# A change to a kernel

A Trainium2 kernel in raw Bass. Each change is traced through the code before it is run; then its result is given, and at the end why.

## The inputs

From the reference program:

~~~python
kernel_name = 'mk_prb_d1_jaxref_r4_7ad9c8'
~~~

The reference program's inputs, by name, type and shape:

~~~text
L0_attn_x: float32 [4, 1024, 256]
L0_attn_qkv_w: float32 [256, 768]
L0_attn_qkv_b: float32 [768]
L0_attn_rq_w: float32 [256, 64]
L0_attn_rq_b: float32 [64]
L0_attn_rkv_w: float32 [256, 128]
L0_attn_rkv_b: float32 [128]
L0_attn_rout_w: float32 [64, 256]
L0_attn_rout_b: float32 [256]
L0_attn_out_w: float32 [256, 256]
L0_attn_out_b: float32 [256]
L0_attn_gl_w: float32 [16, 1]
L0_attn_gr_w: float32 [16, 1]
L0_ffn_gate_w: float32 [64, 256]
L0_ffn_gate_bias: float32 [64]
L0_ffn_We_gate: float32 [64, 256, 128]
L0_ffn_We_up: float32 [64, 256, 128]
L0_ffn_We_down: float32 [64, 128, 256]
L0_ffn_Ws_gate: float32 [256, 128]
L0_ffn_Ws_up: float32 [256, 128]
L0_ffn_Ws_down: float32 [128, 256]
~~~

## The kernel

This version passes the check below. Parts that the changes do not touch are left out, as marked.

~~~python
from contextlib import ExitStack
import concourse.bass as bass
import concourse.mybir as mybir
from concourse.alu_op_type import AluOpType as ALU
ACT = mybir.ActivationFunctionType
AX_X = mybir.AxisListType.X
F32 = mybir.dt.float32
I32 = mybir.dt.int32
U32 = mybir.dt.uint32
BF16 = mybir.dt.bfloat16
P = 128
B, S, D = 4, 1024, 256
T = B * S
NB = T // P
BPS = S // P
DC = D // P
H, HD = 16, 16
HPC = P // HD
NPAIR = H // 2
LD, LH = 64, 4
LHD = LD // LH
VA = HD + 2
NLAT = 64
CH = S // NLAT
LPB = P // CH
PPC = NPAIR // DC
E, F, K = 64, 128, 8
G, TG = 8, 4
EPG = E // G
SCALE = 2.5
TILES = (T * K + E * (P - 1)) // P // 4 * 4 + 4
SLOTS = TILES * P
PAIRS = TILES // 2
PE_ROUND = 8
XS, YS = 4, 2
NX = 4
XN = 8
PER = NB // NX
HALF = NB // 2
MIX = 5
QT = -(-TILES // P)
RING = 8
WE = 3 * D
ROWS = 4
ROUND = 2.0 ** 23
MANY = 9
ZROWS = 4
SCATTER_HALVES = 30
FILL = 3e38
EPS = 1e-5
NEG = -1e30
FLOOR = -1e20
TINY = 1e-30
def build(nc, A, out):
    with ExitStack() as ctx:
        def sb(name, shape, dt=F32):
            return ctx.enter_context(nc.sbuf_tensor(name, shape, dt))
        def ps(name, shape):
            return ctx.enter_context(nc.psum_tensor(name, shape, F32))
        def sem(name):
            return ctx.enter_context(nc.semaphore(name))
        x_all = sb("x_all", [P, NB, D])
        xT_all = sb("xT_all", [P, NB, DC, P])
# ... lines 64 to 73 left out
        bqk = sb("bqk", [P, 2 * DC])
        bv = sb("bv", [P, H, HD + 1])
        brq = sb("brq", [P, 1])
# ... lines 77 to 81 left out
        ident = sb("ident", [P, P])
        own_head = sb("own_head", [P, HPC])
        rk_head = sb("rk_head", [P, LH])
        masks = sb("masks", [P, 3, 2 * P])
        mask = sb("mask", [P, 2 * P])
        lat_wide = sb("lat_wide", [P, NLAT - LPB + NLAT])
        eps = sb("eps", [P, 1])
        stats = sb("stats", [P, NB, 6])
# ... lines 90 to 103 left out
        before = sb("before", [P, P], BF16)
# ... lines 105 to 121 left out
        x_out_st = sb("x_out_st", [P, 2, D])
        idx_st = sb("idx_st", [P, ROWS, K], U32)
        xTs = sb("xTs", [P, DC, P])
        qz = sb("qz", [P, DC, HPC, P])
        kT = sb("kT", [P, 2, DC, P])
        va = sb("va", [P, 2, H, VA])
        oa = sb("oa", [P, H, VA])
        rqT = sb("rqT", [P, P])
        pooledT = sb("pooledT", [P, DC, 2, NLAT])
        rkz = sb("rkz", [P, LH, NLAT])
        rv = sb("rv", [P, LH, LHD + 1])
        sm = sb("sm", [P, 4, 2, 2 * P])
        nmax = sb("nmax", [P, 4, 2])
        pr = sb("pr", [P, 4, 2, 2 * P])
        prT = sb("prT", [P, 2, 2, 2, P])
        lsm = sb("lsm", [P, LH, NLAT])
        lmax = sb("lmax", [P, LH])
        lneg = sb("lneg", [P, LH, NLAT])
# ... lines 140 to 154 left out
        dif = sb("dif", [P, H, HD])
        gate_rows = dif[0:E].rearrange("p h d -> p (h d)")
        mixed = sb("mixed", [P, H, HD])
        rc_t = sm[:].rearrange("p a b (t e) -> p (a b t) e", e=E)
        pr_mem, sm_mem = (x[:].rearrange("p a b t -> p (a b t)") for x in (pr, sm))
        wv_in = pr_mem[:, 0:2 * D].rearrange("p (c n) -> p c n", c=DC)
        bv_in = pr_mem[:, 2 * D:3 * D]
        gate_mul = pr_mem[:, 3 * D:5 * D]
        xs = pr_mem[:, 0:XS * 2 * D].rearrange("p (j a d) -> p j a d", j=XS, a=2)
        ys = sm_mem[:, 0:YS * 2 * D].rearrange("p (j a d) -> p j a d", j=YS, a=2)
        xsT = sm_mem[:, YS * 2 * D:(YS + 2) * 2 * D].rearrange("p (j a c t) -> p j a c t", j=2, a=2, c=DC)
        sgT, hT = (prT[:].rearrange("p a b c t -> p (a b c t)")[:, n * 4 * P:(n + 1) * 4 * P].rearrange("p (j a t) -> p j a t", j=2, a=2)
                   for n in range(2))
        wt = [sb(f"wt{n}", [P, 2, DC, 2 * F]) for n in range(2)]
        zeros = wt[1][:].rearrange("p a c n -> p (a c n)")
        xn_st = sm_mem.rearrange("p (j d) -> p j d", j=XN)
        mixedT = sb("mixedT", [P, DC, P])
        tg = sb("tg", [F, P])
        sg = sb("sg", [F, P])
        hs = sb("hs", [F, P])
        hsT = sb("hsT", [F, P])
        psQ = ps("psQ", [P, 512])
        psV = ps("psV", [P, 512])
        psS = ps("psS", [P, 2, 512])
        psT = ps("psT", [P, 2, 512])
        psM = ps("psM", [P, 512])
        psO = ps("psO", [P, 512])
        turn_banks = (psT[:, 0, :], psT[:, 1, :], psM[:], psO[:])
# ... lines 183 to 206 left out
        xT_staged = sem("xT_staged")
        masks_staged = sem("masks_staged")
        pool_sums = sem("pool_sums")
        gdif_ready = sem("gdif_ready")
        pooled = sem("pooled")
        qk_ready = sem("qk_ready")
        v_ready = sem("v_ready")
        sh_ready = sem("sh_ready")
        q_kept = sem("q_kept")
        k_kept = sem("k_kept")
        v_kept = sem("v_kept")
        rq_kept = sem("rq_kept")
        tg_ready = sem("tg_ready")
        sh_steps = sem("sh_steps")
        hs_ready = sem("hs_ready")
        hs_kept = sem("hs_kept")
        s_ready = sem("s_ready")
        masked = sem("masked")
        probs = sem("probs")
        probs_turned = sem("probs_turned")
        prT_ready = sem("prT_ready")
        pv_pair = sem("pv_pair")
        o_kept = sem("o_kept")
        lat_kv = sem("lat_kv")
        rk_kept = sem("rk_kept")
        lat_s = sem("lat_s")
# ... lines 233 to 284 left out
        slot_rows = nc.dram_tensor("slot_rows", (SLOTS, D), F32, kind="Internal").ap()
        slot_outs = nc.dram_tensor("slot_outs", (SLOTS, D), F32, kind="Internal").ap()
        xn_tiles = nc.dram_tensor("xn_tiles", (NB, P, D), F32, kind="Internal").ap()
# ... lines 288 to 293 left out
        W_ALL = 16 * 20
# ... lines 295 to 383 left out
        def _(pool):
            steps = 0
            def after(ins):
                nonlocal steps
                steps += 1
                ins.then_inc(pool_order, 1)
                pool.wait_ge(pool_order, steps)
            def fill(v, value, tests):
                for pattern, base, mult, op in tests:
                    after(nc.gpsimd.affine_select(out=v, in_=v, compare_op=op, fill=value, base=base,
                                                  pattern=pattern, channel_multiplier=mult))
# ... lines 395 to 409 left out
            fill(own_head[:], 0.0, [([[-HD, HPC]], 0, 1, ALU.is_ge), ([[HD, HPC]], HD - 1, -1, ALU.is_ge)])
            after(nc.gpsimd.memset(rk_head[:], LHD ** -0.5 / CH))
            fill(rk_head[:], 0.0, [([[-LHD, LH]], 0, 1, ALU.is_ge), ([[LHD, LH]], LHD - 1, -1, ALU.is_ge)])
            after(nc.gpsimd.memset(masks[:], 0.0))
            by_slot = masks[:].rearrange("p n (a t) -> p n a t", a=2)
            for n, own in ((0, 0), (1, 0), (2, 1)):
                fill(by_slot[:, n, own, :], NEG, [([[-1, P]], -1, 1, ALU.is_ge)])
            for n, prev in ((1, 1), (2, 0)):
                fill(by_slot[:, n, prev, :], NEG, [([[1, P]], 0, -1, ALU.is_ge), ([[1, P]], -1, 0, ALU.is_ge)])
            after(nc.gpsimd.memset(by_slot[:, 0, 1, :], NEG))
            after(nc.gpsimd.memset(lat_wide[:], 0.0))
            fill(lat_wide[:], NEG, [([[-CH, 2 * NLAT - LPB]], CH * (NLAT - LPB) - CH, 1, ALU.is_ge)])
            after(nc.gpsimd.memset(va[:], 0.0))
            after(nc.gpsimd.memset(va[:, :, :, VA - 1:VA], 1.0))
            after(nc.gpsimd.memset(kT[:, 1, :, :], 0.0))
            after(nc.gpsimd.memset(rv[:], 0.0))
            for par in range(2):
                after(nc.gpsimd.memset(rv[par * NLAT:(par + 1) * NLAT, par::2, LHD:LHD + 1], 1.0))
# ... lines 428 to 430 left out
            pool.wait_ge(w_in, W_ALL)
            nc.gpsimd.tensor_scalar(brk[:], brk[:], float(CH), None, ALU.mult).then_inc(brk_ready, 1)
            def gate_column(dst, src, g, n):
                by_head = lambda x: x.rearrange("p (h d) -> p h d", d=HD)
# ... lines 435 to 559 left out
        def _(pe):
# ... lines 561 to 608 left out
            def project_v(i, nth):
                if nth > 1:
                    pe.wait_ge(acc_done, i - 1)
                if nth:
                    pe.wait_ge(v_kept, DC * i)
                    pe.wait_ge(rq_kept, i)
                for c in range(DC):
                    mm(psV[:, 0:D + H], xTs[:, c, :], wv[:, c].rearrange("p h d -> p (h d)"), start=(c == 0), stop=(c == DC - 1))
                for c in range(DC):
                    last = mm(psV[:, D + H:D + H + P], wrq[:, c, :], xTs[:, c, :], start=(c == 0), stop=(c == DC - 1))
                last.then_inc(v_ready, 1)
            def shared(i):
                pe.wait_ge(q_kept, DC * (i + 1))
                pe.wait_ge(k_kept, DC * (i + 1))
                for n, w in enumerate((wsg, wsu)):
                    for c in range(DC):
                        last = mm(psQ[:, n * P:(n + 1) * P], w[:, c, :], xTs[:, c, :], start=(c == 0), stop=(c == DC - 1))
                last.then_inc(sh_ready, 1)
            def turn_mixed(i, live):
                pe.wait_ge(mixed_ready, i + 1)
# ... lines 629 to 643 left out
            def scores(i, p, nth):
                n = i * NPAIR + p
                c = p // PPC
                if p % PPC == 0:
                    pe.wait_ge(q_kept, DC * i + c + 1)
                    pe.wait_ge(k_kept, DC * i + c + 1)
                if p >= 2 or nth:
                    pe.wait_ge(masked, 2 * (n - 1))
                for par in range(2):
                    last = mm(psS[:, p % 2, par * 2 * P:(par + 1) * 2 * P], qz[:, c, (p % PPC) * 2 + par, :], kT[:, :, c, :],
                              start=True, stop=True)
                last.then_inc(s_ready, 1)
            def turn_probs(i, p, nth):
                n = i * NPAIR + p
                pe.wait_ge(probs, 2 * n + 2)
                if p >= 2 or nth:
                    pe.wait_ge(prT_ready, n - 1)
                for par in range(2):
                    for half in range(2):
                        last = nc.tensor.transpose(psT[:, p % 2, (2 * par + half) * P:(2 * par + half + 1) * P],
                                                   pr[:, p % 4, par, half * P:(half + 1) * P], ident[:])
                last.then_inc(probs_turned, 1)
            def values(i, p, nth):
                n = i * NPAIR + p
                pe.wait_ge(prT_ready, n + 1)
                if p % PPC == 0:
                    pe.wait_ge(v_kept, DC * i + p // PPC + 1)
                if p == 0 and nth:
                    pe.wait_ge(o_kept, i)
                for h in (2 * p, 2 * p + 1):
                    for slot in range(2):
                        last = mm(psO[:, h * VA:(h + 1) * VA], prT[:, p % 2, h % 2, slot, :], va[:, slot, h, :],
                                  start=(slot == 0), stop=(slot == 1))
                last.then_inc(pv_pair, 1)
            def latent_kv(i, nth):
                pe.wait_ge(pooled, i + 1)
                if nth:
                    pe.wait_ge(remote_kept, i)
                for c in range(DC):
                    mm(psM[:, 0:NLAT], wrkv[:, c, :], pooledT[:, c, 0, :], start=(c == 0), stop=(c == DC - 1))
                for c in range(DC):
                    last = mm(psM[:, NLAT:NLAT + LD], pooledT[:, c, :, :].rearrange("p a n -> p (a n)"), wrkv[:, c, LD:2 * LD],
                              start=(c == 0), stop=(c == DC - 1))
                last.then_inc(lat_kv, 1)
# ... lines 688 to 703 left out
            def latent_out_turn(i):
                pe.wait_ge(lat_kept, i + 1)
                nc.tensor.transpose(psM[:, 0:P], lat[:], ident[:]).then_inc(lat_oT, 1)
            def latent_project(i):
                pe.wait_ge(latT_ready, i + 1)
                mm(psM[:, D - H:2 * D], latT[:], wrout[:], start=True, stop=True).then_inc(remote_ready, 1)
            def body(i, nth, live=True, tail=True, last_tail=True, ahead=True):
                for s in range(NPAIR):
                    if live:
                        scores(i, s, nth)
                    if s < 2 and tail:
                        turn_probs(i - 1, s + NPAIR - 2, nth - 1)
                    if s >= 2 and live:
                        turn_probs(i, s - 2, nth)
                    if s == 7 and live:
                        latent_turn(i)
                    if s == 0 and tail:
                        latent_out_turn(i - 1)
                    if s == 0 and tail and last_tail:
                        out_project(i - 2)
                    if s == 1 and live:
                        project_v(i, nth)
                    if s == 1 and tail:
                        latent_project(i - 1)
                    if s == 2 and live:
                        shared(i)
                    if s == 3 and live:
                        latent_kv(i, nth)
                    if s < 3 and tail:
                        values(i - 1, s + NPAIR - 3, nth - 1)
                    if s >= 3 and live:
                        values(i, s - 3, nth)
                    if s == 4 and live:
                        latent_scores(i)
                    if s == 5 and live and ahead:
                        project_qk(i + 1, 2)
                    if s == 7 and live:
                        latent_values(i)
                    if s == 7 and tail:
                        turn_mixed(i - 1, live)
            def attention(start):
                nth = min(start, 2)
                project_qk(start, nth)
                body(start, nth, tail=False, last_tail=False)
                body(start + 1, max(nth, 1), last_tail=False)
                with pe.Fori(start + 2, start + HALF - 1) as i:
                    body(i, 2)
                body(start + HALF - 1, 2, ahead=False)
                body(start + HALF, 2, live=False)
                out_project(start + HALF - 1)
# ... lines 754 to 813 left out
        def _(act):
# ... lines 815 to 821 left out
            def keep_scores(n):
                act.wait_ge(logits, PER // 2 * (n + 1))
                nc.scalar.activation(scores_t[:, n * PER:(n + 1) * PER, :].rearrange("p t e -> p (t e)"), logit_banks[n],
                                     ACT.Sigmoid).then_inc(score_ready, 1)
# ... lines 826 to 836 left out
                if m % 2 == 1 and m >= NX * PER // 2 - 6:
                    keep_scores((m - NX * PER // 2 + 6) // 2)
            keep_scores(NX - 1)
            def keep_k(i, c, nth):
                act.wait_ge(qk_ready, i + 1)
                if c > 0:
                    act.wait_ge(q_kept, DC * (i + 1))
                if nth:
                    act.wait_ge(s_ready, NPAIR * (i - 1) + PPC * (c + 1))
                act.wait_ge(consts, 1)
                nc.scalar.activation(kT[:, bass.ds(i % 2, 1), c, :].rearrange("p a t -> p (a t)"), psQ[:, (DC + c) * P:(DC + c + 1) * P], ACT.Identity,
                                     bias=bqk[:, DC + c:DC + c + 1]).then_inc(k_kept, 1)
            def keep_oa(i, nth):
                act.wait_ge(pv_pair, NPAIR * (i + 1))
                if nth:
                    act.wait_ge(mix_steps, MIX * i)
                nc.scalar.copy(oa[:].rearrange("p h d -> p (h d)"), psO[:, 0:H * VA]).then_inc(o_kept, 1)
            def keep_remote(i, nth):
                act.wait_ge(remote_ready, i + 1)
                if nth:
                    act.wait_ge(mixed_ready, i)
                nc.scalar.copy(remote_z[:], psM[:, D - H:2 * D]).then_inc(remote_kept, 1)
            def gate_tanh(i):
                act.wait_ge(z_ready, i + 1)
                nc.scalar.activation(tz[:], z[:], ACT.Tanh, scale=0.5).then_inc(tz_ready, 1)
            def keep_mixedT(i, nth):
                act.wait_ge(mixed_turned, i + 1)
                if nth:
                    act.wait_ge(out_ready, i)
                nc.scalar.copy(mixedT[:].rearrange("p c t -> p (c t)"), psV[:, 0:D]).then_inc(mixedT_ready, 1)
            def shared_tanh(i, nth):
                act.wait_ge(sh_ready, i + 1)
                if nth:
                    act.wait_ge(hs_ready, i)
                nc.scalar.activation(tg[:], psQ[:, 0:P], ACT.Tanh, scale=0.5).then_inc(tg_ready, 1)
            act.wait_ge(ranks_kept, 1)
            def exps(i, p, nth):
                n = i * NPAIR + p
                if p >= 4 or nth:
                    act.wait_ge(probs_turned, n - 3)
                for par in range(2):
                    act.wait_ge(masked, 2 * n + par + 1)
                    nc.scalar.activation(pr[:, p % 4, par, :], sm[:, p % 4, par, :], ACT.Exp,
                                         bias=nmax[:, p % 4, par:par + 1], scale=-1.0).then_inc(probs, 1)
            def keep_prT(i, p, nth):
                n = i * NPAIR + p
                act.wait_ge(probs_turned, n + 1)
                if p >= 2 or nth:
                    act.wait_ge(pv_pair, n - 1)
                nc.scalar.copy(prT[:, p % 2].rearrange("p a b t -> p (a b t)"), psT[:, p % 2, :]).then_inc(prT_ready, 1)
            def latent_exp(i, nth):
                act.wait_ge(lat_neg, i + 1)
                if nth:
                    act.wait_ge(lat_turned, i)
                nc.scalar.activation(lpr[:], lneg[:], ACT.Exp, scale=-1.0).then_inc(lat_p, 1)
            def keep_lprT(i):
                act.wait_ge(lat_turned, i + 1)
                nc.scalar.copy(lprT[:].rearrange("p a t -> p (a t)"), psM[:, 0:2 * P]).then_inc(lprT_ready, 1)
            def keep_latT(i):
                act.wait_ge(lat_oT, i + 1)
                nc.scalar.copy(latT[:], psM[:, 0:P]).then_inc(latT_ready, 1)
            def keep_hs(i, nth):
                act.wait_ge(hs_ready, i + 1)
                if nth:
                    act.wait_ge(out_ready, i)
                nc.scalar.copy(hsT[:], hs[:]).then_inc(hs_kept, 1)
            def body(i, nth, live=True, tail=True, ahead=True):
                for s in range(NPAIR):
                    if s == 0 and live:
                        keep_k(i, 1, nth)
                    if s == 1 and tail:
                        keep_latT(i - 1)
                        keep_hs(i - 1, nth - 1)
                    if s == 2 and tail:
                        keep_remote(i - 1, nth - 1)
                    if s == 3 and tail:
                        keep_oa(i - 1, nth - 1)
                    if s == 6 and live:
                        latent_exp(i, nth)
                    if s < 2 and tail:
                        keep_prT(i - 1, s + NPAIR - 2, nth - 1)
                    if s >= 2 and live:
                        keep_prT(i, s - 2, nth)
                    if s == 7 and live:
                        keep_lprT(i)
                    if live:
                        exps(i, s, nth)
                    if s == 7 and tail:
                        keep_mixedT(i - 1, nth - 1)
                    if s == 2 and live:
                        shared_tanh(i, nth)
                    if s == 5 and tail:
                        gate_tanh(i - 1)
                    if s == 6 and live and ahead:
                        keep_k(i + 1, 0, 2)
            def attention(start):
                nth = min(start, 2)
                keep_k(start, 0, nth)
                body(start, nth, tail=False)
                body(start + 1, max(nth, 1))
                with act.Fori(start + 2, start + HALF - 1) as i:
                    body(i, 2)
                body(start + HALF - 1, 2, ahead=False)
                body(start + HALF, 2, live=False)
# ... lines 941 to 986 left out
        def _(dve):
# ... lines 988 to 1034 left out
            def bcast(ap, n, at):
                return ap.unsqueeze(at).broadcast_to([*ap.shape[:at], n, *ap.shape[at:]])
# ... lines 1037 to 1124 left out
            then(last)
            ts(slot_idx[:], slot8[:], 1.0, None, ALU.subtract).then_inc(slots_ready, 1)
            def slot_weights(t, n, places):
                for k in places:
                    v.scalar_tensor_tensor(small[:, n * 2 + k // 4, (k % 4) * E:(k % 4 + 1) * E], sc_t[:, t, :], slot8[:, t, k:k + 1],
                                           scores_t[:, t, :], ALU.is_equal, ALU.mult, accum_out=w8[:, t, k:k + 1])
            def stage(i, nth):
                if nth:
                    dve.wait_ge(sh_ready, i)
                v.tensor_copy(xTs[:], xT_all[:, i, :, :]).then_inc(xT_staged, 1)
            def pool_chunks(i, blk, nth):
                if nth:
                    dve.wait_ge(lat_kv, i)
                dve.wait_ge(xT_staged, i + 1)
                src = xTs[:].rearrange("p c (n t) -> p c n t", t=CH)
                v.tensor_reduce(pooledT[:, :, 0, bass.ds(blk * LPB, LPB)], src, AX_X, ALU.add).then_inc(pool_sums, 1)
                dve.wait_ge(pool_sums, i + 1)
                v.tensor_copy(pooledT[:, :, 1, :], pooledT[:, :, 0, :]).then_inc(pooled, 1)
            def stage_mask(i, blk, nth):
                which = (blk + BPS - 1) // BPS + blk % 2
                if not isinstance(which, int):
                    which = dve.snap(which)
                if nth:
                    dve.wait_ge(masked, 2 * NPAIR * i)
                v.tensor_copy(mask[:], masks[:, bass.ds(which, 1), :].rearrange("p a t -> p (a t)")).then_inc(masks_staged, 1)
                dve.wait_ge(masks_staged, i + 1)
            def mix_step(ins, i, n):
                ins.then_inc(mix_steps, 1)
                return i * MIX + n
            def mix_sums(i):
                dve.wait_ge(o_kept, i + 1)
                at = mix_step(v.tensor_scalar(den1[:], oa[:, :, VA - 1], TINY, None, ALU.max), i, 1)
                dve.wait_ge(mix_steps, at)
                at = mix_step(v.reciprocal(rec[:], den1[:]), i, 2)
                dve.wait_ge(mix_steps, at)
                mix_step(v.tensor_tensor(zl[:], oa[:, :, HD], rec[:], ALU.mult), i, 3)
                at = mix_step(v.tensor_tensor(local[:], oa[:, :, 0:HD], bcast(rec[:], HD, 2), ALU.mult), i, 4)
                dve.wait_ge(mix_steps, at)
                dve.wait_ge(remote_kept, i + 1)
                v.tensor_tensor(z[:], zl[:], remote_z[:, D:D + H], ALU.add).then_inc(z_ready, 1)
                mix_step(v.tensor_tensor(dif[:], local[:], remote, ALU.subtract), i, 5)
            def mix(i):
                dve.wait_ge(tz_ready, i + 1)
                dve.wait_ge(mix_steps, i * MIX + 5)
                v.scalar_tensor_tensor(dif[:], bcast(tz[:], HD, 2), 1.0, dif[:], ALU.add, ALU.mult).then_inc(gdif_ready, 1)
                dve.wait_ge(gdif_ready, i + 1)
                v.scalar_tensor_tensor(mixed[:], dif[:], 0.5, remote, ALU.mult, ALU.add).then_inc(mixed_ready, 1)
            def keep_q(i, c, nth):
                if c == 0:
                    dve.wait_ge(k_kept, DC * i + 1)
                if nth:
                    dve.wait_ge(s_ready, NPAIR * (i - 1) + PPC * (c + 1))
                v.scalar_tensor_tensor(qz[:, c, :, :], bcast(psQ[:, c * P:(c + 1) * P], HPC, 1), bqk[:, c:c + 1],
                                       bcast(own_head[:], P, 2), ALU.add, ALU.mult).then_inc(q_kept, 1)
            def keep_v(i, c, nth):
                dve.wait_ge(v_ready, i + 1)
                if nth:
                    dve.wait_ge(pv_pair, NPAIR * (i - 1) + PPC * (c + 1))
                heads = slice(c * HPC, (c + 1) * HPC)
                v.tensor_tensor(va[:, bass.ds(i % 2, 1), heads, 0:HD + 1].rearrange("p a h d -> p (a h) d"), psV[:, 0:D + H].rearrange("p (h d) -> p h d", h=H)[:, heads, :],
                                bv[:, heads, :], ALU.add).then_inc(v_kept, 1)
            def keep_rq(i, nth):
                if nth:
                    dve.wait_ge(lat_s, i)
                v.tensor_scalar(rqT[:], psV[:, D + H:D + H + P], brq[:], None, ALU.add).then_inc(rq_kept, 1)
            def keep_rkv(i):
                dve.wait_ge(lat_kv, i + 1)
                v.scalar_tensor_tensor(rkz[:], bcast(psM[:, 0:NLAT], LH, 1), brk[:], bcast(rk_head[:], NLAT, 2),
                                       ALU.add, ALU.mult).then_inc(rk_kept, 1)
                for par in range(2):
                    r = slice(par * NLAT, (par + 1) * NLAT)
                    v.scalar_tensor_tensor(rv[r, par::2, 0:LHD],
                                           psM[r, NLAT:NLAT + LD].rearrange("p (h d) -> p h d", h=LH)[:, par::2, :], 1.0 / CH,
                                           brv[r, :].rearrange("p (h d) -> p h d", h=LH)[:, par::2, :],
                                           ALU.mult, ALU.add).then_inc(rk_kept, 1)
# ... lines 1200 to 1219 left out
            def keep_shared(i, nth):
                dve.wait_ge(tg_ready, i + 1)
                v.scalar_tensor_tensor(sg[:], tg[:], 1.0, psQ[:, 0:P], ALU.add, ALU.mult).then_inc(sh_steps, 1)
                dve.wait_ge(sh_steps, i + 1)
                if nth:
                    dve.wait_ge(hs_kept, i)
                v.scalar_tensor_tensor(hs[:], sg[:], 0.5, psQ[:, P:2 * P], ALU.mult, ALU.mult).then_inc(hs_ready, 1)
            def accumulate(i):
                dve.wait_ge(out_ready, i + 1)
                v.tensor_tensor(x_all[:, i, :], psV[:, D:2 * D], x_all[:, i, :], ALU.add).then_inc(acc_done, 1)
            def mask_pair(i, p, nth):
                n = i * NPAIR + p
                dve.wait_ge(s_ready, n + 1)
                if p >= 4 or nth:
                    dve.wait_ge(probs, 2 * (n - 3))
                v.memset(met[:, p % 4:p % 4 + 1], 0.0)
                for par in range(2):
                    v.tensor_tensor_reduce(sm[:, p % 4, par, :], psS[:, p % 2, par * 2 * P:(par + 1) * 2 * P],
                                           mask[:], -1.0, -FLOOR, ALU.add, ALU.min,
                                           nmax[:, p % 4, par:par + 1]).then_inc(masked, 1)
            def body(i, blk, nth, live=True, tail=True, ahead=True, last_tail=True, next_blk=None, combining=False):
                if live:
                    stage_mask(i, blk, nth)
                    keep_q(i, 1, nth)
                for s in range(NPAIR):
                    if live:
                        mask_pair(i, s, nth)
                    if s == 0 and tail and last_tail:
                        accumulate(i - 2)
                    if s == 2 and live:
                        keep_v(i, 0, nth)
                        keep_rq(i, nth)
                    if s == 3 and live:
                        keep_v(i, 1, nth)
                        keep_rkv(i)
                        keep_shared(i, nth)
                        if ahead:
                            stage(i + 1, 1)
                    if s == 4 and tail:
                        mix_sums(i - 1)
                    if s == 5 and live:
                        latent_max(i, blk)
                        if ahead:
                            pool_chunks(i + 1, next_blk, 1)
                    if s == 6 and tail:
                        mix(i - 1)
                    if s == 6 and live and ahead:
                        keep_q(i + 1, 0, 2 if nth else 1)
                    if s == 7 and live:
                        latent_out(i)
                    if combining:
                        n = s // 4
                        combine(2 * (i - HALF - 1) + n, 2 * ((i + 1) % 2) + n, range(s % 4 * 2, s % 4 * 2 + 2))
            def combine(t, j, terms):
                for k in terms:
# ... lines 1275 to 1279 left out
                    ins = v.scalar_tensor_tensor(x_all[:, t, :], row, w8[:, t, k:k + 1], x_all[:, t, :], ALU.mult, ALU.add)
                    ins.then_inc(combine_steps if k < K - 1 else combined, 1)
            def attention(start, combining):
                nth = min(start, 2)
                stage(start, nth)
                pool_chunks(start, 0, nth)
                keep_q(start, 0, nth)
                if combining:
                    for j in range(YS):
                        dve.wait_ge(y_out[j], 16 * (PAIRS // YS))
                    dve.wait_ge(gu_ready, PAIRS)
                body(start, 0, nth, tail=False, next_blk=1)
                body(start + 1, 1, max(nth, 1), last_tail=False, next_blk=2, combining=combining)
                with dve.Fori(start + 2, start + HALF - 1) as i:
                    body(i, i % BPS, 2, next_blk=(i + 1) % BPS, combining=combining)
                body(start + HALF - 1, BPS - 1, 2, ahead=False, combining=combining)
                body(start + HALF, None, 2, live=False)
                accumulate(start + HALF - 1)
                if combining:
                    for n in range(2):
                        combine(NB - 2 + n, 2 + n, range(K))
# ... lines 1301 to 1342 left out
_INS = ['L0_attn_x', 'L0_attn_qkv_w', 'L0_attn_qkv_b', 'L0_attn_rq_w', 'L0_attn_rq_b', 'L0_attn_rkv_w', 'L0_attn_rkv_b',
# ... lines 1344 to 1346 left out
def kernel(**inputs):
# ... lines 1348 to 1352 left out
    for name in _INS:
        arrays[f"in_{name}"] = np.ascontiguousarray(inputs[name])
        aps[name] = nc.dram_tensor(f"in_{name}", arrays[f"in_{name}"].shape, F32, kind="ExternalInput").ap()
    out = nc.dram_tensor("out", (B, S, D), F32, kind="ExternalOutput").ap()
# ... lines 1357 to 1360 left out
~~~

## The check

Each version is built for the chip and then run in the instruction-level simulator with its race detector on. The run must end, and the outputs must be finite and agree with the reference within bounds. A version can fail by a data race, a semaphore race, a deadlock, NaN or inf, wrong values, a read of memory that it has not written, or a refusal by the build. The simulator fills memory that was never written with NaN and refuses most reads of bytes that still belong to an earlier tile.

## Change 1, to the kernel above

~~~diff
--- before.py
+++ after.py
@@ -20,6 +20,9 @@
 LD, LH = 64, 4
 LHD = LD // LH
 VA = HD + 2
+UQ = P // 2
+WIN = P + UQ
+PV = 4 * VA
 NLAT = 64
 CH = S // NLAT
 LPB = P // CH
@@ -82,8 +85,7 @@
         ident = sb("ident", [P, P])
         own_head = sb("own_head", [P, HPC])
         rk_head = sb("rk_head", [P, LH])
-        masks = sb("masks", [P, 3, 2 * P])
-        mask = sb("mask", [P, 2 * P])
+        masks = sb("masks", [P, 2, 2 * WIN])
         lat_wide = sb("lat_wide", [P, NLAT - LPB + NLAT])
         eps = sb("eps", [P, 1])
         stats = sb("stats", [P, NB, 6])
@@ -122,18 +124,23 @@
         x_out_st = sb("x_out_st", [P, 2, D])
         idx_st = sb("idx_st", [P, ROWS, K], U32)
         xTs = sb("xTs", [P, DC, P])
-        qz = sb("qz", [P, DC, HPC, P])
-        kT = sb("kT", [P, 2, DC, P])
+        qT = sb("qT", [P, DC, P])
+        qz = sb("qz", [P, DC, 2, HPC, UQ])
+        kT = sb("kT", [P, DC, 2 * P])
         va = sb("va", [P, 2, H, VA])
+        v_mid = sb("v_mid", [P, NPAIR, PV])
         oa = sb("oa", [P, H, VA])
         rqT = sb("rqT", [P, P])
         pooledT = sb("pooledT", [P, DC, 2, NLAT])
         rkz = sb("rkz", [P, LH, NLAT])
         rv = sb("rv", [P, LH, LHD + 1])
-        sm = sb("sm", [P, 4, 2, 2 * P])
+        sm_mem = sb("sm", [P, 8 * D])
         nmax = sb("nmax", [P, 4, 2])
-        pr = sb("pr", [P, 4, 2, 2 * P])
-        prT = sb("prT", [P, 2, 2, 2, P])
+        pr_mem = sb("pr", [P, 8 * D])
+        prT_mem = sb("prT", [P, 8 * P])
+        sm, pr = (m[:, 0:8 * WIN].rearrange("p (a b t) -> p a b t", a=4, b=2) for m in (sm_mem, pr_mem))
+        mask = pr_mem[:, 8 * WIN:10 * WIN]
+        prT = prT_mem[:, 0:6 * P].rearrange("p (j a t) -> p j a t", j=2, a=3)
         lsm = sb("lsm", [P, LH, NLAT])
         lmax = sb("lmax", [P, LH])
         lneg = sb("lneg", [P, LH, NLAT])
@@ -155,19 +162,18 @@
         dif = sb("dif", [P, H, HD])
         gate_rows = dif[0:E].rearrange("p h d -> p (h d)")
         mixed = sb("mixed", [P, H, HD])
-        rc_t = sm[:].rearrange("p a b (t e) -> p (a b t) e", e=E)
-        pr_mem, sm_mem = (x[:].rearrange("p a b t -> p (a b t)") for x in (pr, sm))
+        rc_t = sm_mem[:].rearrange("p (t e) -> p t e", e=E)
         wv_in = pr_mem[:, 0:2 * D].rearrange("p (c n) -> p c n", c=DC)
         bv_in = pr_mem[:, 2 * D:3 * D]
         gate_mul = pr_mem[:, 3 * D:5 * D]
         xs = pr_mem[:, 0:XS * 2 * D].rearrange("p (j a d) -> p j a d", j=XS, a=2)
         ys = sm_mem[:, 0:YS * 2 * D].rearrange("p (j a d) -> p j a d", j=YS, a=2)
         xsT = sm_mem[:, YS * 2 * D:(YS + 2) * 2 * D].rearrange("p (j a c t) -> p j a c t", j=2, a=2, c=DC)
-        sgT, hT = (prT[:].rearrange("p a b c t -> p (a b c t)")[:, n * 4 * P:(n + 1) * 4 * P].rearrange("p (j a t) -> p j a t", j=2, a=2)
+        sgT, hT = (prT_mem[:, n * 4 * P:(n + 1) * 4 * P].rearrange("p (j a t) -> p j a t", j=2, a=2)
                    for n in range(2))
         wt = [sb(f"wt{n}", [P, 2, DC, 2 * F]) for n in range(2)]
         zeros = wt[1][:].rearrange("p a c n -> p (a c n)")
-        xn_st = sm_mem.rearrange("p (j d) -> p j d", j=XN)
+        xn_st = sm_mem[:].rearrange("p (j d) -> p j d", j=XN)
         mixedT = sb("mixedT", [P, DC, P])
         tg = sb("tg", [F, P])
         sg = sb("sg", [F, P])
@@ -175,8 +181,8 @@
         hsT = sb("hsT", [F, P])
         psQ = ps("psQ", [P, 512])
         psV = ps("psV", [P, 512])
-        psS = ps("psS", [P, 2, 512])
-        psT = ps("psT", [P, 2, 512])
+        psST = ps("psST", [P, 4, 512])
+        psS, psT = psST[:, 0:2, :], psST[:, 2:4, :]
         psM = ps("psM", [P, 512])
         psO = ps("psO", [P, 512])
         turn_banks = (psT[:, 0, :], psT[:, 1, :], psM[:], psO[:])
@@ -212,9 +218,13 @@
         qk_ready = sem("qk_ready")
         v_ready = sem("v_ready")
         sh_ready = sem("sh_ready")
+        q_staged = sem("q_staged")
         q_kept = sem("q_kept")
+        k_shifted = sem("k_shifted")
         k_kept = sem("k_kept")
         v_kept = sem("v_kept")
+        v_shifted = sem("v_shifted")
+        v_mid_kept = sem("v_mid_kept")
         rq_kept = sem("rq_kept")
         tg_ready = sem("tg_ready")
         sh_steps = sem("sh_steps")
@@ -410,18 +420,22 @@
             fill(own_head[:], 0.0, [([[-HD, HPC]], 0, 1, ALU.is_ge), ([[HD, HPC]], HD - 1, -1, ALU.is_ge)])
             after(nc.gpsimd.memset(rk_head[:], LHD ** -0.5 / CH))
             fill(rk_head[:], 0.0, [([[-LHD, LH]], 0, 1, ALU.is_ge), ([[LHD, LH]], LHD - 1, -1, ALU.is_ge)])
-            after(nc.gpsimd.memset(masks[:], 0.0))
-            by_slot = masks[:].rearrange("p n (a t) -> p n a t", a=2)
-            for n, own in ((0, 0), (1, 0), (2, 1)):
-                fill(by_slot[:, n, own, :], NEG, [([[-1, P]], -1, 1, ALU.is_ge)])
-            for n, prev in ((1, 1), (2, 0)):
-                fill(by_slot[:, n, prev, :], NEG, [([[1, P]], 0, -1, ALU.is_ge), ([[1, P]], -1, 0, ALU.is_ge)])
-            after(nc.gpsimd.memset(by_slot[:, 0, 1, :], NEG))
+            units = lambda x: x.rearrange("p (u t) -> p u t", u=2)
+            second = gate_mul[:, 0:2 * WIN]
+            for rows_of, shift in ((masks[:, 1, :], 0), (second, UQ)):
+                after(nc.gpsimd.memset(rows_of, 0.0))
+                fill(units(rows_of), NEG, [([[0, 2], [1, WIN]], shift, -1, ALU.is_ge), ([[0, 2], [-1, WIN]], P - 1 - shift, 1, ALU.is_ge)])
+                fill(units(rows_of)[:, 0, :], NEG, [([[1, WIN]], -1 - shift, 1, ALU.is_ge)])
+            after(nc.gpsimd.tensor_copy(masks[UQ:P, 1, :], second[UQ:P, :]))
+            after(nc.gpsimd.tensor_copy(masks[:, 0, :], masks[:, 1, :]))
+            after(nc.gpsimd.memset(units(masks[:, 0, :])[:, 0, 0:P], NEG))
+            after(nc.gpsimd.memset(units(masks[:, 0, :])[:, 1, 0:UQ], NEG))
             after(nc.gpsimd.memset(lat_wide[:], 0.0))
             fill(lat_wide[:], NEG, [([[-CH, 2 * NLAT - LPB]], CH * (NLAT - LPB) - CH, 1, ALU.is_ge)])
             after(nc.gpsimd.memset(va[:], 0.0))
             after(nc.gpsimd.memset(va[:, :, :, VA - 1:VA], 1.0))
-            after(nc.gpsimd.memset(kT[:, 1, :, :], 0.0))
+            after(nc.gpsimd.memset(v_mid[:], 0.0))
+            after(nc.gpsimd.memset(kT[:], 0.0))
             after(nc.gpsimd.memset(rv[:], 0.0))
             for par in range(2):
                 after(nc.gpsimd.memset(rv[par * NLAT:(par + 1) * NLAT, par::2, LHD:LHD + 1], 1.0))
@@ -618,7 +632,7 @@
                     last = mm(psV[:, D + H:D + H + P], wrq[:, c, :], xTs[:, c, :], start=(c == 0), stop=(c == DC - 1))
                 last.then_inc(v_ready, 1)
             def shared(i):
-                pe.wait_ge(q_kept, DC * (i + 1))
+                pe.wait_ge(q_staged, DC * (i + 1))
                 pe.wait_ge(k_kept, DC * (i + 1))
                 for n, w in enumerate((wsg, wsu)):
                     for c in range(DC):
@@ -649,32 +663,34 @@
                     pe.wait_ge(k_kept, DC * i + c + 1)
                 if p >= 2 or nth:
                     pe.wait_ge(masked, 2 * (n - 1))
-                for par in range(2):
-                    last = mm(psS[:, p % 2, par * 2 * P:(par + 1) * 2 * P], qz[:, c, (p % PPC) * 2 + par, :], kT[:, :, c, :],
-                              start=True, stop=True)
+                heads = slice(p % PPC * 2, p % PPC * 2 + 2)
+                for u in range(2):
+                    last = mm(psS[:, p % 2, u * WIN:(u + 1) * WIN], qz[:, c, u, heads, :].rearrange("p h t -> p (h t)"),
+                              kT[:, c, u * UQ:u * UQ + WIN], start=True, stop=True)
                 last.then_inc(s_ready, 1)
+            def out_of(p):
+                return psO[:, p * PV:(p + 1) * PV] if p < PPC else psST[:, p - PPC, 2 * WIN:2 * WIN + PV]
             def turn_probs(i, p, nth):
                 n = i * NPAIR + p
                 pe.wait_ge(probs, 2 * n + 2)
                 if p >= 2 or nth:
                     pe.wait_ge(prT_ready, n - 1)
-                for par in range(2):
-                    for half in range(2):
-                        last = nc.tensor.transpose(psT[:, p % 2, (2 * par + half) * P:(2 * par + half + 1) * P],
-                                                   pr[:, p % 4, par, half * P:(half + 1) * P], ident[:])
+                flat = pr[:, p % 4, :, :].rearrange("p u t -> p (u t)")
+                for a in range(3):
+                    last = nc.tensor.transpose(psT[:, p % 2, a * P:(a + 1) * P], flat[:, a * P:(a + 1) * P], ident[:])
                 last.then_inc(probs_turned, 1)
             def values(i, p, nth):
                 n = i * NPAIR + p
                 pe.wait_ge(prT_ready, n + 1)
                 if p % PPC == 0:
-                    pe.wait_ge(v_kept, DC * i + p // PPC + 1)
-                if p == 0 and nth:
-                    pe.wait_ge(o_kept, i)
-                for h in (2 * p, 2 * p + 1):
-                    for slot in range(2):
-                        last = mm(psO[:, h * VA:(h + 1) * VA], prT[:, p % 2, h % 2, slot, :], va[:, slot, h, :],
-                                  start=(slot == 0), stop=(slot == 1))
-                last.then_inc(pv_pair, 1)
+                    pe.wait_ge(v_mid_kept, DC * i + p // PPC + 1)
+                    if nth:
+                        pe.wait_ge(o_kept, DC * (i - 1) + p // PPC + 1)
+                dst = out_of(p)
+                v_of = lambda slot: va[:, slot, 2 * p:2 * p + 2, :].rearrange("p h d -> p (h d)")
+                mm(dst, prT[:, p % 2, 1, :], v_mid[:, p, :], start=True, stop=False)
+                mm(dst[:, 0:2 * VA], prT[:, p % 2, 0, :], v_of(0), start=False, stop=False)
+                mm(dst[:, 2 * VA:PV], prT[:, p % 2, 2, :], v_of(1), start=False, stop=True).then_inc(pv_pair, 1)
             def latent_kv(i, nth):
                 pe.wait_ge(pooled, i + 1)
                 if nth:
@@ -837,20 +853,51 @@
                 if m % 2 == 1 and m >= NX * PER // 2 - 6:
                     keep_scores((m - NX * PER // 2 + 6) // 2)
             keep_scores(NX - 1)
-            def keep_k(i, c, nth):
+            def shift_k(i, c):
+                act.wait_ge(s_ready, NPAIR * (i - 1) + PPC * (c + 1))
+                nc.scalar.copy(kT[:, c, 0:P], kT[:, c, P:2 * P]).then_inc(k_shifted, 1)
+            def keep_qk(i, c, nth):
                 act.wait_ge(qk_ready, i + 1)
-                if c > 0:
-                    act.wait_ge(q_kept, DC * (i + 1))
-                if nth:
-                    act.wait_ge(s_ready, NPAIR * (i - 1) + PPC * (c + 1))
+                if nth:
+                    act.wait_ge(q_kept, DC * (i - 1) + c + 1)
+                nc.scalar.activation(qT[:, c, :], psQ[:, c * P:(c + 1) * P], ACT.Identity, bias=bqk[:, c:c + 1]).then_inc(q_staged, 1)
                 act.wait_ge(consts, 1)
-                nc.scalar.activation(kT[:, bass.ds(i % 2, 1), c, :].rearrange("p a t -> p (a t)"), psQ[:, (DC + c) * P:(DC + c + 1) * P], ACT.Identity,
+                if nth:
+                    act.wait_ge(k_shifted, DC * (i - 1) + c + 1)
+                nc.scalar.activation(kT[:, c, P:2 * P], psQ[:, (DC + c) * P:(DC + c + 1) * P], ACT.Identity,
                                      bias=bqk[:, DC + c:DC + c + 1]).then_inc(k_kept, 1)
-            def keep_oa(i, nth):
-                act.wait_ge(pv_pair, NPAIR * (i + 1))
+            def stage(i, nth):
+                if nth:
+                    act.wait_ge(sh_ready, i)
+                    act.wait_ge(pooled, i)
+                nc.scalar.copy(xTs[:], xT_all[:, bass.ds(i, 1), :, :].rearrange("p a c t -> p (a c) t")).then_inc(xT_staged, 1)
+            def keep_rq(i, nth):
+                act.wait_ge(v_ready, i + 1)
+                if nth:
+                    act.wait_ge(lat_s, i)
+                nc.scalar.activation(rqT[:], psV[:, D + H:D + H + P], ACT.Identity, bias=brq[:]).then_inc(rq_kept, 1)
+            def shift_v(i, c):
+                act.wait_ge(pv_pair, NPAIR * (i - 1) + PPC * (c + 1))
+                heads = slice(c * HPC, (c + 1) * HPC)
+                nc.scalar.copy(va[:, 0, heads, :], va[:, 1, heads, :])
+                nc.scalar.copy(v_mid[UQ:P, c * PPC:(c + 1) * PPC, 2 * VA:PV],
+                               va[UQ:P, 1, heads, :].rearrange("p (n b) d -> p n (b d)", b=2)).then_inc(v_shifted, 1)
+            def keep_v_mid(i, c):
+                act.wait_ge(v_kept, DC * i + c + 1)
+                heads = slice(c * HPC, (c + 1) * HPC)
+                nc.scalar.copy(v_mid[0:UQ, c * PPC:(c + 1) * PPC, 0:2 * VA],
+                               va[0:UQ, 1, heads, :].rearrange("p (n b) d -> p n (b d)", b=2)).then_inc(v_mid_kept, 1)
+            def keep_oa(i, c, nth):
+                act.wait_ge(pv_pair, NPAIR * i + PPC * (c + 1))
                 if nth:
                     act.wait_ge(mix_steps, MIX * i)
-                nc.scalar.copy(oa[:].rearrange("p h d -> p (h d)"), psO[:, 0:H * VA]).then_inc(o_kept, 1)
+                for u in range(2):
+                    for b in range(2):
+                        r = slice(b * UQ, (b + 1) * UQ)
+                        src = psO[r, 0:PPC * PV].rearrange("p (n w) -> p n w", n=PPC) if c == 0 else psST[r, :, 2 * WIN:2 * WIN + PV]
+                        at = (2 * u + b) * VA
+                        last = nc.scalar.copy(oa[u * UQ:(u + 1) * UQ, c * HPC + b:(c + 1) * HPC:2, :], src[:, :, at:at + VA])
+                last.then_inc(o_kept, 1)
             def keep_remote(i, nth):
                 act.wait_ge(remote_ready, i + 1)
                 if nth:
@@ -883,7 +930,7 @@
                 act.wait_ge(probs_turned, n + 1)
                 if p >= 2 or nth:
                     act.wait_ge(pv_pair, n - 1)
-                nc.scalar.copy(prT[:, p % 2].rearrange("p a b t -> p (a b t)"), psT[:, p % 2, :]).then_inc(prT_ready, 1)
+                nc.scalar.copy(prT[:, p % 2].rearrange("p a t -> p (a t)"), psT[:, p % 2, 0:3 * P]).then_inc(prT_ready, 1)
             def latent_exp(i, nth):
                 act.wait_ge(lat_neg, i + 1)
                 if nth:
@@ -902,15 +949,19 @@
                 nc.scalar.copy(hsT[:], hs[:]).then_inc(hs_kept, 1)
             def body(i, nth, live=True, tail=True, ahead=True):
                 for s in range(NPAIR):
-                    if s == 0 and live:
-                        keep_k(i, 1, nth)
+                    if s == 0 and live and nth:
+                        shift_k(i, 1)
+                    if s == 5 and live and ahead:
+                        shift_k(i + 1, 0)
                     if s == 1 and tail:
                         keep_latT(i - 1)
                         keep_hs(i - 1, nth - 1)
                     if s == 2 and tail:
                         keep_remote(i - 1, nth - 1)
-                    if s == 3 and tail:
-                        keep_oa(i - 1, nth - 1)
+                    if s == 1 and live and nth:
+                        shift_v(i, 0)
+                    if s == 3 and live and nth:
+                        shift_v(i, 1)
                     if s == 6 and live:
                         latent_exp(i, nth)
                     if s < 2 and tail:
@@ -919,19 +970,36 @@
                         keep_prT(i, s - 2, nth)
                     if s == 7 and live:
                         keep_lprT(i)
+                    if s == 3 and live:
+                        keep_v_mid(i, 0)
+                    if s == 4 and live:
+                        keep_v_mid(i, 1)
+                        if ahead:
+                            stage(i + 1, 1)
                     if live:
                         exps(i, s, nth)
+                    if s == 2 and live:
+                        keep_rq(i, nth)
+                    if s == 3 and tail:
+                        keep_oa(i - 1, 1, nth - 1)
                     if s == 7 and tail:
                         keep_mixedT(i - 1, nth - 1)
+                    if s == 7 and live:
+                        keep_oa(i, 0, nth)
                     if s == 2 and live:
                         shared_tanh(i, nth)
                     if s == 5 and tail:
                         gate_tanh(i - 1)
+                    if s == 0 and live:
+                        keep_qk(i, 1, nth)
                     if s == 6 and live and ahead:
-                        keep_k(i + 1, 0, 2)
+                        keep_qk(i + 1, 0, 2)
             def attention(start):
                 nth = min(start, 2)
-                keep_k(start, 0, nth)
+                stage(start, nth)
+                if nth:
+                    shift_k(start, 0)
+                keep_qk(start, 0, nth)
                 body(start, nth, tail=False)
                 body(start + 1, max(nth, 1))
                 with act.Fori(start + 2, start + HALF - 1) as i:
@@ -1128,10 +1196,6 @@
                 for k in places:
                     v.scalar_tensor_tensor(small[:, n * 2 + k // 4, (k % 4) * E:(k % 4 + 1) * E], sc_t[:, t, :], slot8[:, t, k:k + 1],
                                            scores_t[:, t, :], ALU.is_equal, ALU.mult, accum_out=w8[:, t, k:k + 1])
-            def stage(i, nth):
-                if nth:
-                    dve.wait_ge(sh_ready, i)
-                v.tensor_copy(xTs[:], xT_all[:, i, :, :]).then_inc(xT_staged, 1)
             def pool_chunks(i, blk, nth):
                 if nth:
                     dve.wait_ge(lat_kv, i)
@@ -1141,18 +1205,18 @@
                 dve.wait_ge(pool_sums, i + 1)
                 v.tensor_copy(pooledT[:, :, 1, :], pooledT[:, :, 0, :]).then_inc(pooled, 1)
             def stage_mask(i, blk, nth):
-                which = (blk + BPS - 1) // BPS + blk % 2
+                which = (blk + BPS - 1) // BPS
                 if not isinstance(which, int):
                     which = dve.snap(which)
                 if nth:
                     dve.wait_ge(masked, 2 * NPAIR * i)
-                v.tensor_copy(mask[:], masks[:, bass.ds(which, 1), :].rearrange("p a t -> p (a t)")).then_inc(masks_staged, 1)
+                v.tensor_copy(mask, masks[:, bass.ds(which, 1), :].rearrange("p a t -> p (a t)")).then_inc(masks_staged, 1)
                 dve.wait_ge(masks_staged, i + 1)
             def mix_step(ins, i, n):
                 ins.then_inc(mix_steps, 1)
                 return i * MIX + n
             def mix_sums(i):
-                dve.wait_ge(o_kept, i + 1)
+                dve.wait_ge(o_kept, DC * (i + 1))
                 at = mix_step(v.tensor_scalar(den1[:], oa[:, :, VA - 1], TINY, None, ALU.max), i, 1)
                 dve.wait_ge(mix_steps, at)
                 at = mix_step(v.reciprocal(rec[:], den1[:]), i, 2)
@@ -1170,23 +1234,18 @@
                 dve.wait_ge(gdif_ready, i + 1)
                 v.scalar_tensor_tensor(mixed[:], dif[:], 0.5, remote, ALU.mult, ALU.add).then_inc(mixed_ready, 1)
             def keep_q(i, c, nth):
-                if c == 0:
-                    dve.wait_ge(k_kept, DC * i + 1)
+                dve.wait_ge(q_staged, DC * i + c + 1)
                 if nth:
                     dve.wait_ge(s_ready, NPAIR * (i - 1) + PPC * (c + 1))
-                v.scalar_tensor_tensor(qz[:, c, :, :], bcast(psQ[:, c * P:(c + 1) * P], HPC, 1), bqk[:, c:c + 1],
-                                       bcast(own_head[:], P, 2), ALU.add, ALU.mult).then_inc(q_kept, 1)
+                v.tensor_tensor(qz[:, c, :, :, :], bcast(qT[:, c, :].rearrange("p (u t) -> p u t", u=2), HPC, 2),
+                                bcast(bcast(own_head[:], UQ, 2), 2, 1), ALU.mult).then_inc(q_kept, 1)
             def keep_v(i, c, nth):
                 dve.wait_ge(v_ready, i + 1)
                 if nth:
-                    dve.wait_ge(pv_pair, NPAIR * (i - 1) + PPC * (c + 1))
+                    dve.wait_ge(v_shifted, DC * (i - 1) + c + 1)
                 heads = slice(c * HPC, (c + 1) * HPC)
-                v.tensor_tensor(va[:, bass.ds(i % 2, 1), heads, 0:HD + 1].rearrange("p a h d -> p (a h) d"), psV[:, 0:D + H].rearrange("p (h d) -> p h d", h=H)[:, heads, :],
+                v.tensor_tensor(va[:, 1, heads, 0:HD + 1], psV[:, 0:D + H].rearrange("p (h d) -> p h d", h=H)[:, heads, :],
                                 bv[:, heads, :], ALU.add).then_inc(v_kept, 1)
-            def keep_rq(i, nth):
-                if nth:
-                    dve.wait_ge(lat_s, i)
-                v.tensor_scalar(rqT[:], psV[:, D + H:D + H + P], brq[:], None, ALU.add).then_inc(rq_kept, 1)
             def keep_rkv(i):
                 dve.wait_ge(lat_kv, i + 1)
                 v.scalar_tensor_tensor(rkz[:], bcast(psM[:, 0:NLAT], LH, 1), brk[:], bcast(rk_head[:], NLAT, 2),
@@ -1233,28 +1292,26 @@
                 if p >= 4 or nth:
                     dve.wait_ge(probs, 2 * (n - 3))
                 v.memset(met[:, p % 4:p % 4 + 1], 0.0)
-                for par in range(2):
-                    v.tensor_tensor_reduce(sm[:, p % 4, par, :], psS[:, p % 2, par * 2 * P:(par + 1) * 2 * P],
-                                           mask[:], -1.0, -FLOOR, ALU.add, ALU.min,
-                                           nmax[:, p % 4, par:par + 1]).then_inc(masked, 1)
+                for u in range(2):
+                    v.tensor_tensor_reduce(sm[:, p % 4, u, :], psS[:, p % 2, u * WIN:(u + 1) * WIN],
+                                           mask[:, u * WIN:(u + 1) * WIN], -1.0, -FLOOR, ALU.add, ALU.min,
+                                           nmax[:, p % 4, u:u + 1]).then_inc(masked, 1)
             def body(i, blk, nth, live=True, tail=True, ahead=True, last_tail=True, next_blk=None, combining=False):
                 if live:
                     stage_mask(i, blk, nth)
-                    keep_q(i, 1, nth)
                 for s in range(NPAIR):
                     if live:
                         mask_pair(i, s, nth)
                     if s == 0 and tail and last_tail:
                         accumulate(i - 2)
+                    if s == 1 and live:
+                        keep_q(i, 1, nth)
                     if s == 2 and live:
                         keep_v(i, 0, nth)
-                        keep_rq(i, nth)
                     if s == 3 and live:
                         keep_v(i, 1, nth)
                         keep_rkv(i)
                         keep_shared(i, nth)
-                        if ahead:
-                            stage(i + 1, 1)
                     if s == 4 and tail:
                         mix_sums(i - 1)
                     if s == 5 and live:
@@ -1281,7 +1338,6 @@
                     ins.then_inc(combine_steps if k < K - 1 else combined, 1)
             def attention(start, combining):
                 nth = min(start, 2)
-                stage(start, nth)
                 pool_chunks(start, 0, nth)
                 keep_q(start, 0, nth)
                 if combining:
~~~

### Trace

1. The diff, hunk by hunk.
- Constants: `UQ`=64, `WIN`=192, `PV`=72. `masks` becomes [P,2,384].
- `qT`, `v_mid` are new. `qz`, `kT`, `sm`, `pr`, `prT` are reshaped, and `mask` lives at `pr_mem[:,1536:1920]`.
- `psS` and `psT` become banks 0-1 and 2-3 of one `psST`.
- New semaphores: `q_staged`, `k_shifted`, `v_shifted`, `v_mid_kept`.
- Pool: masks rebuilt with `second` as scratch; `v_mid` and `kT` zeroed.
- PE: scores per unit, three transposes, three value matmuls; pairs 4-7 output to `psST[:, p-4, 384:456]`.
- ACT: `shift_k`, `keep_qk`, `stage`, `keep_rq`, `shift_v`, `keep_v_mid`, split `keep_oa`.
- DVE: `stage` and `keep_rq` removed; `keep_q` reads `qT`; `keep_v` writes `va[:,1]`; `mask_pair` runs per unit.

2. Do the masks keep the old key set? The old mask kept own key < r, prev key >= r, and prev key >= 1. In both units the new window column w equals prev key t at w=t. `[[0,2],[1,WIN]], shift, -1` keeps w >= t; `P - 1 - shift, 1` keeps w <= t+127; the third test drops only w=0, t=0 in unit 0. For rows 64-127 shift 64 gives the same t. Block 0 blanks w<128 in unit 0 and w<64 in unit 1, exactly the previous block. `which` is 0 for blk 0 and 1 for 1..7. The key set is unchanged.

3. Do transposes and values pair up? Flat columns 0-127 are unit 0, prev keys 0-127. Columns 128-255 are unit 0 own keys 0-63, then unit 1 prev keys 64-127. Columns 256-383 are unit 1 own keys. `v_mid[0:UQ, .., 0:2*VA]` holds own keys 0-63 and `v_mid[UQ:P, .., 2*VA:PV]` holds prev keys 64-127, with zeros elsewhere. The first matmul, `start=True`, covers all 72 columns, and the other two add on 0:36 and 36:72. No other PE instruction sits between the three, so no foreign start clears their bits. `keep_oa` takes row half b and column (2u+b)*18 into head 2n+b, rows of u. The arithmetic is right.

4. K and Q counts. At i=0 there is no shift, and `keep_qk(0,c)` follows `consts` for kT. At i=1, `shift_k(1,0)` waits `s_ready` 4, and `keep_qk(1,0)` waits `k_shifted` 1 and `q_kept` 1. At i=16, `shift_k(16,0)` waits `s_ready` 124. Scores wait `k_kept`, which follows `k_shifted`. `keep_q(i,1)` now runs in DVE slot 1 and is first needed by scores pair 4. The `bqk` read comes before `wait_ge(consts, 1)`; earlier ACT waits and `project_qk` are left out, so nothing is concluded from that.

5. V counts. At i=1, `shift_v(1,0)` waits `pv_pair` 4; `keep_v(1,0)` waits `v_shifted` 1; `keep_v_mid(1,0)` waits `v_kept` 3; values wait `v_mid_kept` 3. `shift_v(1,1)` waits `pv_pair` 8, which PE slot 2 delivers after `keep_prT(0,7)` in ACT slot 1. The chain moves forward with no cycle.

6. `stage(i+1)` in ACT slot 4 waits `sh_ready` i+1 (PE slot 2) and `pooled` i+1, which DVE issued in slot 5 of the previous body. `shared` needs `q_staged` from ACT slot 0. `keep_oa(i,0)` in slot 7 needs `pv_pair` 8i+4 (PE slot 6) and `mix_steps` 5i (DVE slot 4). `mix_sums` asks 2(i+1). No deadlock appears.

7. Does `mask` inside `pr_mem` clash? `pr` ends at column 1536. `wv_in`, `bv_in` and `gate_mul` end at 1280. `xs` covers 2048, but the second attention writes after the `y_out` and `gu_ready` waits. This is disjoint or ordered.

8. Who else touches bank 0 when `values(i,4)` writes it? PE slot 7 runs `scores(i,7)`, `turn_probs(i,5)`, `latent_turn`, `values(i,4)`. With i=1, n=15: scores wait `masked` 28, meaning pairs up to 13 (pair 5). `turn_probs` waits `probs` 28, again pair 5. `values(1,4)` waits `prT_ready` 13, `v_mid_kept` 4 and `o_kept` 2; ACT issues `keep_prT(1,4)` before `exps(1,6)`. None needs `mask_pair(1,6)`, which reads `psS[:, 0, 0:384]`, the same bank and all four quadrants. `latent_turn` is left out, though `latent_exp` depends on DVE slot 5, before `mask_pair` 6. `values(i,5)` against `mask_pair(i,7)` in bank 1 has the same gap.

9. Pairs 6 and 7 in banks 2 and 3: the last `psT[:,0]` read is `keep_prT(i,6)`, and `values(i,6)` waits for it; pair 7 likewise. Those writes are ordered.

10. The reader side is wider. `keep_oa(i-1,1)` in ACT slot 3 reads `psST[r, :, 2 * WIN:2 * WIN + PV]`, all four banks. It waits only `pv_pair` 8i and `mix_steps`. Meanwhile PE `scores(i,4)` needs `masked` 2(8i+3), pairs through 2, and then writes bank 0; DVE `mask_pair(i,4)` then reads bank 0. Neither waits on `o_kept`. `turn_probs(i,2)` writes bank 2 after `probs` of pair 2 and `prT_ready` 8i+1, also without `o_kept`. The bytes are disjoint; the banks are not. The Trainium skill's PSUM page says two engines in one bank and quadrant at once collide even at disjoint columns, reads against reads included.

11. `psV` as well: ACT `keep_rq(i)` and DVE `keep_v(i,0)` both wait only `v_ready` i+1 and read one bank. Before, both were DVE. The earlier code kept such accesses apart: `keep_k` with c>0 waited `q_kept`, and `latent_kv` still waits `remote_kept` although its columns 0:128 miss 240:512.

12. Weighing: mask, layout, counts and byte-level ordering hold. The faults are unordered bank sharing: `keep_oa(i-1,1)` over banks 0-3 against scores, transposes and `mask_pair` is the broadest. At i=0, `values(0,4)` against `mask_pair(0,6)` and `keep_rq(0)` against `keep_v(0,0)` come earliest. The forecast is a PSUM bank conflict reported as a data race; the remaining doubt is whether the detector compares banks or only bytes.

Verdict before the run: it fails with a data race (chance of passing: 36 in 100).

### Result

The version failed with a data race.

~~~text
PsumBankConflict: PSUM bank conflict (core 0): Activation READ(psV) and the earlier DVE READ(psV) both use PSUM bank 1, partitions 0-31, and nothing orders them: the earlier instruction is DVE instruction #284 and engine Activation is only synchronized with DVE instructions through #283.
Prior Instruction I-7306 : DVE TensorTensor wait:S[v_ready]>=1 out=[dt.float32@va_set+288:[[576, 128], [18, 8], [1, 17]]] in=[dt.float32@psV_set:[[512, 128], [1, 136]], dt.float32@bv_set:[[272, 128], [1, 136]]] op=AluOpType.add  update:S[v_kept]++1
Current Instruction I-5012 : ACT Activation wait:S[v_ready]>=1 out=[dt.float32@rqT_set:[[128, 128], [1, 128]]] in=[dt.float32@psV_set+272:[[512, 128], [1, 128]], dt.float32@brq_set:[[1, 128], [1, 1]], 1, 0] func=ActivationFunctionType.Identity  update:S[rq_kept]++1
~~~

## Trying a fix

Step 11 found it: the earlier DVE read is `keep_v(0,0)`, the Activation read is `keep_rq(0)`, both after `v_ready` 1 in PSUM bank 1; instruction #284 is unordered. Steps 8 and 10 name the same slip in `psST`: `values` against `mask_pair`, `keep_oa` against `scores`.

~~~diff
--- before.py
+++ after.py
@@ -664,4 +664,6 @@
                 if p >= 2 or nth:
                     pe.wait_ge(masked, 2 * (n - 1))
+                if p == PPC and nth:
+                    pe.wait_ge(o_kept, DC * i)
                 heads = slice(p % PPC * 2, p % PPC * 2 + 2)
                 for u in range(2):
@@ -687,4 +689,6 @@
                     if nth:
                         pe.wait_ge(o_kept, DC * (i - 1) + p // PPC + 1)
+                if PPC <= p < PPC + 2:
+                    pe.wait_ge(masked, 2 * (n + 3))
                 dst = out_of(p)
                 v_of = lambda slot: va[:, slot, 2 * p:2 * p + 2, :].rearrange("p h d -> p (h d)")
@@ -1242,4 +1246,5 @@
             def keep_v(i, c, nth):
                 dve.wait_ge(v_ready, i + 1)
+                dve.wait_ge(rq_kept, i + 1)
                 if nth:
                     dve.wait_ge(v_shifted, DC * (i - 1) + c + 1)
~~~

`keep_v` now follows `keep_rq`, which needs nothing from DVE past `mask_pair(i,2)`. Values pairs 4 and 5 wait for mask pairs 6 and 7. `keep_oa(i-1,1)` follows `exps(i,3)` and `keep_prT(i,1)`, and `scores(i,4)` waits for `o_kept` 2i, so neighbours in all four banks are ordered. Every count is reached from earlier slots. The doubt is left-out lines, chiefly how ACT is ordered after whatever fills `brq`, and the phases between attentions. Chance of passing: 70 in 100.

The patched version passed the check.

The patched version, not run on a chip, passes, so the added order closes the reported pair without deadlock. One run tested three hunks together, so the `masked` and `o_kept` waits are not proven singly. The patch cures the fault and keeps `keep_rq` on ACT, giving up overlap of these reads. For pair 5, "wait for mask pairs 6 and 7" likely repeats order that `lat_kept` gives. Making `keep_rq` wait for `keep_v(i, 0)` alone would not do: at i=0 `keep_v(0, 1)` reads the same bank and waits for nothing from ACT after `keep_rq(0)`. "Every count is reached from earlier slots" is not exact either: `rq_kept` i+1 comes from ACT slot 2, the slot in which `keep_v(i, 0)` waits for it, and that is safe because `keep_rq(i)` needs nothing from DVE beyond `mask_pair(i, 2)`.

## Why change 1 failed

The deciding rule is in the message and on the Trainium skill's PSUM page: ScalarE and VectorE accesses to one bank and quadrant must be ordered, reads against reads included. In the passing kernel both reads stood in DVE's in-order queue, so a shared wait on the producer was enough. A chip would be harmed if the two overlap: the page measures an error status and wrong data for ScalarE-read with VectorE-read at disjoint columns.

The trace in hindsight. Step 11 decided it, naming the reported pair; step 12 ranked the `keep_oa` conflict as broadest, but listed this pair among the earliest.

Step 2, "In both units the new window column w equals prev key t at w=t", is false: unit 1 starts at `kT` column 64, so w = t - 64.

Step 11, "both wait only `v_ready` i+1", holds at i=0; later `keep_rq` also waits `lat_s` and `keep_v` waits `v_shifted`.

Step 8's "the same gap" for `values(i,5)` is likely false: `latent_out_turn` waits `lat_kept` first, though `latent_out` is left out. Step 8 also leaned on unseen `latent_turn`.

The detector compares banks, not only bytes. The conflicts of step 10 and of `values(i,4)` in step 8 were never reported by a run. The patched version orders them by waits, but no run shows whether the check would have refused them.

To carry over. When a PSUM read moves to another engine, list every access to that bank and quadrant by the remaining engines, disjoint columns and reads included, and find an order between each pair, by one wait or a chain of them; a shared producer semaphore orders neither reader against the other.
